# Order of the VectorEngine's row work (scaling, low parts, first weight's low part) in the prologue of `project`

A Trainium2 kernel in raw Bass, reviewed for correctness before it was run.

## The reference

~~~python
import numpy as np
import jax
import jax.numpy as jnp
def _softmax(x, axis=-1):
    return jax.nn.softmax(x, axis=axis)
def _gelu(x):
    return jax.nn.gelu(x, approximate=True)
def _silu(x):
    return jax.nn.silu(x)
def _sigmoid(x):
    return jax.nn.sigmoid(x)
def _layernorm(x, axis=-1, eps=1e-05):
    m = jnp.mean(x, axis=axis, keepdims=True)
    v = jnp.var(x, axis=axis, keepdims=True)
    return (x - m) / jnp.sqrt(v + eps)
def _scatter_add(tgt, idx, src, axis=0):
    return tgt.at[idx].add(src)
def _segment_sum(src, seg, n):
    return jax.ops.segment_sum(src, seg, n)
kernel_name = 'mk_xattn_ffn_d2_seqx_r2_418c9f'
def setup_inputs(seed: int=0):
    np.random.seed(seed)
    _w = jnp.asarray
    def _rec_inputs():
        import jax
        import jax.numpy as jnp
        _rk = jax.random.key(seed)
        x = -0.0002928 + 1 * jax.random.normal(jax.random.fold_in(_rk, 1), (8, 100, 512), jnp.float32)
        _lenS = 100 - jax.random.randint(jax.random.fold_in(_rk, 7), (8,), 0, max(1, 100 // 4) + 1, jnp.int32)
        _lenS2 = 722 - jax.random.randint(jax.random.fold_in(_rk, 8), (8,), 0, max(1, 722 // 4) + 1, jnp.int32)
        _ctx_1024P = jax.random.normal(jax.random.fold_in(_rk, 11), (8, 16, 512), jnp.float32)
        _ctx_1024c = jax.random.dirichlet(jax.random.fold_in(_rk, 511), 0.3 * jnp.ones((16,), jnp.float32), (8, 722))
        _ctx_1024t = jnp.einsum('bsk,bkd->bsd', _ctx_1024c, _ctx_1024P)
        _ctx_1024t = _ctx_1024t * jax.lax.rsqrt(jnp.mean(jnp.square(_ctx_1024t)) + 1e-12) * 0.953939
        ctx_1024 = -1.39393e-06 + 0.999914 * (_ctx_1024t + 0.3 * jax.random.normal(jax.random.fold_in(_rk, 611), (8, 722, 512), jnp.float32))
        return (x, ctx_1024)
    x, ctx_1024 = _rec_inputs()
    def _L0_xattn_setup():
        import jax, jax.numpy as jnp
        import numpy as np
        N_EMBD = 512
        N_HEADS = 16
        HEAD_DIM = N_EMBD // N_HEADS
        key = jax.random.key(seed)
        ks = jax.random.split(key, 12)
        B, T, S, C = (2, 1024, 1024, N_EMBD)
        std = 1.0 / np.sqrt(C)
        inp = {'x': jax.random.normal(ks[0], (B, T, C), dtype=jnp.float32), 'context': jax.random.normal(ks[1], (B, S, C), dtype=jnp.float32), 'q_w': jax.random.uniform(ks[2], (C, C), minval=-std, maxval=std, dtype=jnp.float32), 'q_b': jax.random.uniform(ks[3], (C,), minval=-std, maxval=std, dtype=jnp.float32), 'k_w': jax.random.uniform(ks[4], (C, C), minval=-std, maxval=std, dtype=jnp.float32), 'k_b': jax.random.uniform(ks[5], (C,), minval=-std, maxval=std, dtype=jnp.float32), 'v_w': jax.random.uniform(ks[6], (C, C), minval=-std, maxval=std, dtype=jnp.float32), 'v_b': jax.random.uniform(ks[7], (C,), minval=-std, maxval=std, dtype=jnp.float32), 'o_w': jax.random.uniform(ks[8], (C, C), minval=-std, maxval=std, dtype=jnp.float32), 'o_b': jax.random.uniform(ks[9], (C,), minval=-std, maxval=std, dtype=jnp.float32)}
        return inp
    _L0_xattn_all = _L0_xattn_setup()
    _L0_xattn_in = {k: v for k, v in _L0_xattn_all.items() if k in ('q_w', 'q_b', 'k_w', 'k_b', 'v_w', 'v_b', 'o_w', 'o_b')}
    del _L0_xattn_all
    def _L0_ffn_setup():
        import jax, jax.numpy as jnp
        import numpy as np
        D = 512
        E = 8
        K = 2
        DF = 2048
        B, S = (2, 1024)
        EPS_LN = 1e-05
        EPS_TOPK = 1e-08
        def _xavier(key, shape, fan_in, fan_out, dtype=jnp.float32):
            bound = float(np.sqrt(6.0 / (fan_in + fan_out)))
            return jax.random.uniform(key, shape, dtype, -bound, bound)
        key = jax.random.key(seed)
        kx, kg, k1, k2 = jax.random.split(key, 4)
        return {'x': jax.random.normal(kx, (B, S, D), jnp.float32), 'gamma': jnp.ones((D,), jnp.float32), 'beta': jnp.zeros((D,), jnp.float32), 'Wg': _xavier(kg, (E, D), D, E), 'bg': jnp.zeros((E,), jnp.float32), 'W1': _xavier(k1, (E, DF, D), D, DF), 'b1': jnp.zeros((E, DF), jnp.float32), 'W2': _xavier(k2, (E, D, DF), DF, D), 'b2': jnp.zeros((E, D), jnp.float32)}
    _L0_ffn_all = _L0_ffn_setup()
    _L0_ffn_in = {k: v for k, v in _L0_ffn_all.items() if k in ('gamma', 'beta', 'Wg', 'bg', 'W1', 'b1', 'W2', 'b2')}
    del _L0_ffn_all
    def _L1_xattn_setup():
        import jax, jax.numpy as jnp
        import numpy as np
        DIM = 512
        HEADS = 16
        DIM_HEAD = 64
        INNER = HEADS * DIM_HEAD
        EPS = 1e-05
        def _split_heads(t):
            b, n, _ = t.shape
            return t.reshape(b, n, HEADS, DIM_HEAD).transpose(0, 2, 1, 3)
        key = jax.random.key(seed)
        ks = jax.random.split(key, 9)
        b, n, m = (2, 1024, 128)
        s = DIM ** (-0.5)
        return {'x': jax.random.normal(ks[0], (b, n, DIM), jnp.float32), 'memories': jax.random.normal(ks[1], (b, m, DIM), jnp.float32), 'ln_g': jnp.ones((DIM,), jnp.float32), 'ln_b': jnp.zeros((DIM,), jnp.float32), 'Wq': jax.random.normal(ks[2], (DIM, INNER), jnp.float32) * s, 'Wkv': jax.random.normal(ks[3], (DIM, 2 * INNER), jnp.float32) * s, 'Wm': jax.random.normal(ks[4], (DIM, INNER), jnp.float32) * s, 'Wo': jax.random.normal(ks[5], (INNER, DIM), jnp.float32) * s, 'bo': jnp.zeros((DIM,), jnp.float32)}
    _L1_xattn_all = _L1_xattn_setup()
    _L1_xattn_in = {k: v for k, v in _L1_xattn_all.items() if k in ('ln_g', 'ln_b', 'Wq', 'Wkv', 'Wm', 'Wo', 'bo')}
    del _L1_xattn_all
    def _L1_ffn_setup():
        import jax, jax.numpy as jnp
        import numpy as np
        D_MODEL = 512
        D_FFN = 1024
        N_EXPERTS = 8
        TOP_K = 2
        B, S = (2, 1024)
        LN_EPS = 1e-05
        key = jax.random.key(seed)
        ks = jax.random.split(key, 6)
        scale = 0.02
        x = jax.random.normal(ks[0], (B, S, D_MODEL), dtype=jnp.float32)
        w_router = jax.random.normal(ks[1], (N_EXPERTS, D_MODEL), dtype=jnp.float32) * scale
        w_gate = jax.random.normal(ks[2], (N_EXPERTS, D_FFN, D_MODEL), dtype=jnp.float32) * scale
        w_up = jax.random.normal(ks[3], (N_EXPERTS, D_FFN, D_MODEL), dtype=jnp.float32) * scale
        w_down = jax.random.normal(ks[4], (N_EXPERTS, D_MODEL, D_FFN), dtype=jnp.float32) * scale
        ln_gamma = jnp.ones((D_MODEL,), dtype=jnp.float32)
        ln_beta = jnp.zeros((D_MODEL,), dtype=jnp.float32)
        return {'x': x, 'w_router': w_router, 'w_gate': w_gate, 'w_up': w_up, 'w_down': w_down, 'ln_gamma': ln_gamma, 'ln_beta': ln_beta}
    _L1_ffn_all = _L1_ffn_setup()
    _L1_ffn_in = {k: v for k, v in _L1_ffn_all.items() if k in ('w_router', 'w_gate', 'w_up', 'w_down', 'ln_gamma', 'ln_beta')}
    del _L1_ffn_all
    return {'x': x, 'ctx_1024': ctx_1024, 'L0_xattn_q_w': _L0_xattn_in['q_w'], 'L0_xattn_q_b': _L0_xattn_in['q_b'], 'L0_xattn_k_w': _L0_xattn_in['k_w'], 'L0_xattn_k_b': _L0_xattn_in['k_b'], 'L0_xattn_v_w': _L0_xattn_in['v_w'], 'L0_xattn_v_b': _L0_xattn_in['v_b'], 'L0_xattn_o_w': _L0_xattn_in['o_w'], 'L0_xattn_o_b': _L0_xattn_in['o_b'], 'L0_ffn_gamma': _L0_ffn_in['gamma'], 'L0_ffn_beta': _L0_ffn_in['beta'], 'L0_ffn_Wg': _L0_ffn_in['Wg'], 'L0_ffn_bg': _L0_ffn_in['bg'], 'L0_ffn_W1': _L0_ffn_in['W1'], 'L0_ffn_b1': _L0_ffn_in['b1'], 'L0_ffn_W2': _L0_ffn_in['W2'], 'L0_ffn_b2': _L0_ffn_in['b2'], 'L1_xattn_ln_g': _L1_xattn_in['ln_g'], 'L1_xattn_ln_b': _L1_xattn_in['ln_b'], 'L1_xattn_Wq': _L1_xattn_in['Wq'], 'L1_xattn_Wkv': _L1_xattn_in['Wkv'], 'L1_xattn_Wm': _L1_xattn_in['Wm'], 'L1_xattn_Wo': _L1_xattn_in['Wo'], 'L1_xattn_bo': _L1_xattn_in['bo'], 'L1_ffn_w_router': _L1_ffn_in['w_router'], 'L1_ffn_w_gate': _L1_ffn_in['w_gate'], 'L1_ffn_w_up': _L1_ffn_in['w_up'], 'L1_ffn_w_down': _L1_ffn_in['w_down'], 'L1_ffn_ln_gamma': _L1_ffn_in['ln_gamma'], 'L1_ffn_ln_beta': _L1_ffn_in['ln_beta']}
def reference(x, ctx_1024, L0_xattn_q_w, L0_xattn_q_b, L0_xattn_k_w, L0_xattn_k_b, L0_xattn_v_w, L0_xattn_v_b, L0_xattn_o_w, L0_xattn_o_b, L0_ffn_gamma, L0_ffn_beta, L0_ffn_Wg, L0_ffn_bg, L0_ffn_W1, L0_ffn_b1, L0_ffn_W2, L0_ffn_b2, L1_xattn_ln_g, L1_xattn_ln_b, L1_xattn_Wq, L1_xattn_Wkv, L1_xattn_Wm, L1_xattn_Wo, L1_xattn_bo, L1_ffn_w_router, L1_ffn_w_gate, L1_ffn_w_up, L1_ffn_w_down, L1_ffn_ln_gamma, L1_ffn_ln_beta):
    import jax
    import jax.numpy as jnp
    def _L0_xattn_ref(x, context, q_w, q_b, k_w, k_b, v_w, v_b, o_w, o_b):
        import jax, jax.numpy as jnp
        import numpy as np
        N_EMBD = 512
        N_HEADS = 16
        HEAD_DIM = N_EMBD // N_HEADS
        B, T, C = x.shape
        S = context.shape[1]
        H, D = (N_HEADS, HEAD_DIM)
        q = (x @ q_w + q_b).reshape(B, T, H, D).transpose(0, 2, 1, 3)
        k = (context @ k_w + k_b).reshape(B, S, H, D).transpose(0, 2, 1, 3)
        v = (context @ v_w + v_b).reshape(B, S, H, D).transpose(0, 2, 1, 3)
        att = jnp.einsum('bhtd,bhsd->bhts', q, k) / jnp.sqrt(jnp.float32(D))
        causal = jnp.tril(jnp.ones((T, S), dtype=bool))
        att = jnp.where(causal[None, None, :, :], att, -jnp.inf)
        att = jax.nn.softmax(att, axis=-1)
        y = jnp.einsum('bhts,bhsd->bhtd', att, v)
        y = y.transpose(0, 2, 1, 3).reshape(B, T, C)
        return y @ o_w + o_b
    def _L0_ffn_ref(x, gamma, beta, Wg, bg, W1, b1, W2, b2):
        import jax, jax.numpy as jnp
        import numpy as np
        D = 512
        E = 8
        K = 2
        DF = 2048
        B, S = (2, 1024)
        EPS_LN = 1e-05
        EPS_TOPK = 1e-08
        def _xavier(key, shape, fan_in, fan_out, dtype=jnp.float32):
            bound = float(np.sqrt(6.0 / (fan_in + fan_out)))
            return jax.random.uniform(key, shape, dtype, -bound, bound)
        b, s, d = x.shape
        mu = jnp.mean(x, axis=-1, keepdims=True)
        var = jnp.mean((x - mu) ** 2, axis=-1, keepdims=True)
        xn = (x - mu) / jnp.sqrt(var + EPS_LN) * gamma + beta
        xf = xn.reshape(-1, d)
        logits = xf @ Wg.T + bg
        probs = jax.nn.softmax(logits, axis=-1)
        tp, ti = jax.lax.top_k(probs, K)
        tp = tp / (jnp.sum(tp, axis=-1, keepdims=True) + EPS_TOPK)
        w = jnp.sum(jax.nn.one_hot(ti, E, dtype=xf.dtype) * tp[..., None], axis=1)
        h = jax.nn.gelu(jnp.einsum('td,efd->tef', xf, W1) + b1, approximate=False)
        y = jnp.einsum('tef,edf->ted', h, W2) + b2
        out = jnp.einsum('ted,te->td', y, w)
        return x + out.reshape(b, s, d)
    def _L1_xattn_ref(x, memories, ln_g, ln_b, Wq, Wkv, Wm, Wo, bo):
        import jax, jax.numpy as jnp
        import numpy as np
        DIM = 512
        HEADS = 16
        DIM_HEAD = 64
        INNER = HEADS * DIM_HEAD
        EPS = 1e-05
        def _split_heads(t):
            b, n, _ = t.shape
            return t.reshape(b, n, HEADS, DIM_HEAD).transpose(0, 2, 1, 3)
        mu = jnp.mean(x, axis=-1, keepdims=True)
        var = jnp.mean(jnp.square(x - mu), axis=-1, keepdims=True)
        xn = (x - mu) * jax.lax.rsqrt(var + EPS) * ln_g + ln_b
        q = _split_heads(xn @ Wq)
        kv = xn @ Wkv
        k = _split_heads(kv[..., :INNER])
        v = _split_heads(kv[..., INNER:])
        mem = _split_heads(memories @ Wm)
        k = jnp.concatenate([k, mem], axis=2)
        v = jnp.concatenate([v, mem], axis=2)
        scale = DIM_HEAD ** (-0.5)
        dots = jnp.einsum('bhid,bhjd->bhij', q, k) * scale
        attn = jax.nn.softmax(dots, axis=-1)
        out = jnp.einsum('bhij,bhjd->bhid', attn, v)
        b, h, n, d = out.shape
        out = out.transpose(0, 2, 1, 3).reshape(b, n, h * d)
        return out @ Wo + bo
    def _L1_ffn_ref(x, w_router, w_gate, w_up, w_down, ln_gamma, ln_beta):
        import jax, jax.numpy as jnp
        import numpy as np
        D_MODEL = 512
        D_FFN = 1024
        N_EXPERTS = 8
        TOP_K = 2
        B, S = (2, 1024)
        LN_EPS = 1e-05
        logits = jnp.einsum('bsd,ed->bse', x, w_router)
        top_vals, top_idx = jax.lax.top_k(logits, TOP_K)
        rw = jax.nn.softmax(top_vals, axis=-1)
        gate = jnp.einsum('bsd,efd->ebsf', x, w_gate)
        up = jnp.einsum('bsd,efd->ebsf', x, w_up)
        h = jax.nn.silu(gate) * up
        y = jnp.einsum('ebsf,edf->bsed', h, w_down)
        sel = jnp.take_along_axis(y, top_idx[..., None], axis=2)
        out = jnp.sum(rw[..., None] * sel, axis=2)
        mu = jnp.mean(out, axis=-1, keepdims=True)
        var = jnp.mean(jnp.square(out - mu), axis=-1, keepdims=True)
        out = (out - mu) * jax.lax.rsqrt(var + LN_EPS)
        return out * ln_gamma + ln_beta
    x = x + _L0_xattn_ref(_layernorm(x, axis=-1), ctx_1024, L0_xattn_q_w, L0_xattn_q_b, L0_xattn_k_w, L0_xattn_k_b, L0_xattn_v_w, L0_xattn_v_b, L0_xattn_o_w, L0_xattn_o_b)
    x = x + _L0_ffn_ref(_layernorm(x, axis=-1), L0_ffn_gamma, L0_ffn_beta, L0_ffn_Wg, L0_ffn_bg, L0_ffn_W1, L0_ffn_b1, L0_ffn_W2, L0_ffn_b2)
    x = x + _L1_xattn_ref(_layernorm(x, axis=-1), ctx_1024, L1_xattn_ln_g, L1_xattn_ln_b, L1_xattn_Wq, L1_xattn_Wkv, L1_xattn_Wm, L1_xattn_Wo, L1_xattn_bo)
    x = x + _L1_ffn_ref(_layernorm(x, axis=-1), L1_ffn_w_router, L1_ffn_w_gate, L1_ffn_w_up, L1_ffn_w_down, L1_ffn_ln_gamma, L1_ffn_ln_beta)
    return x
_drawn_inputs = setup_inputs
def setup_inputs(seed=0):
    import zlib
    import numpy as np
    out = dict(_drawn_inputs(seed))
    spreads = {'L0_ffn_gamma': (1.0, 0.2),
     'L0_ffn_beta': (0.0, 0.1),
     'L0_ffn_bg': (0.0, 0.1),
     'L0_ffn_b1': (0.0, 0.1),
     'L0_ffn_b2': (0.0, 0.1),
     'L1_xattn_ln_g': (1.0, 0.2),
     'L1_xattn_ln_b': (0.0, 0.1),
     'L1_xattn_bo': (0.0, 0.1),
     'L1_ffn_ln_gamma': (1.0, 0.2),
     'L1_ffn_ln_beta': (0.0, 0.1)}
    factors = {'L0_xattn_q_b': 5.116, 'L0_xattn_k_b': 8.0}
    for name, (base, spread) in spreads.items():
        noise = np.random.default_rng([zlib.crc32(name.encode()), seed]).standard_normal(out[name].shape)
        drawn = base * np.exp(spread * noise) if base else spread * noise
        out[name] = jnp.asarray(drawn.astype(out[name].dtype))
    for name, factor in factors.items():
        out[name] = (out[name] * factor).astype(out[name].dtype)
    return out
~~~

## The kernel before

This version deadlocked:

~~~text
DeadlockException: Deadlock detected!
simulate(): machine quiescent with 19 timeline(s) still parked — deadlock:
  core 0 I-2831: parked on SemWait { wait: SyncWait { sync_type: semaphore, id: 119, ant_name: Some("p_lo_done"), wait_mode: sem_ge_imm, wait_value: Some(3), wait_reg: None }, receive_overhead_ns: 0 }
  core 0 I-2845: parked on SemWait { wait: SyncWait { sync_type: semaphore, id: 122, ant_name: Some("p_staged_lo"), wait_mode: sem_ge_imm, wait_value: Some(8), wait_reg: None }, receive_overhead_ns: 8 }
  core 0 I-2947: parked on SemWait { wait: SyncWait { sync_type: semaphore, id: 109, ant_name: Some("p_xl"), wait_mode: sem_ge_imm, wait_value: Some(4), wait_reg: None }, receive_overhead_ns: 12 }
  core 0 I-3658: parked on SemWait { wait: SyncWait { sync_type: semaphore, id: 104, ant_name: Some("p_transposed"), wait_mode: sem_ge_imm, wait_value: Some(5), wait_reg: None }, receive_overhead_ns: 7 }
  core 0 I-3659: parked on DeviceAcquire { device: Engine { engine: DVE, component: WAIT_STAGE }, role: OTHER, parts: DeviceParts { mask: 65535, mode: 0 } }
  core 0 I-3661: parked on DeviceAcquire { device: Engine { engine: DVE, component: WAIT_STAGE }, role: OTHER, parts: DeviceParts { mask: 65535, mode: 0 } }
  core 0 I-3663: parked on DeviceAcquire { device: Engine { engine: DVE, component: WAIT_STAGE }, role: OTHER, parts: DeviceParts { mask: 65535, mode: 0 } }
[cut]
~~~

Parts that the change does not touch are left out, as marked.

~~~python
from contextlib import ExitStack
import numpy as np
import concourse.bass as bass
from concourse import mybir
F32 = mybir.dt.float32
F32R = mybir.dt.float32r
I32 = mybir.dt.int32
U32 = mybir.dt.uint32
ALU = mybir.AluOpType
ACT = mybir.ActivationFunctionType
AX = mybir.AxisListType.X
B, T, D, S = 8, 100, 512, 722
DC = D // 128
E = 8
CAP = 256
PASSES = (2 * B * T + E * (CAP - 1)) // CAP
LEAST = -(-2 * B * T // CAP)
H0, HD0 = 16, 32
H1, HD1 = 16, 64
INNER = H1 * HD1
IC = INNER // 128
KEYS = T + S
HALF = KEYS // 2
SHALF = S // 2
MB = [(T + 128 * i, min(128, KEYS - T - 128 * i)) for i in range(-(-S // 128))]
KB1 = [(0, T)] + MB
EPS = 1e-5
NEG = -1.0e30
# ... lines 29 to 39 left out
class Core:
    def __init__(self, nc, ctx, a):
        self.nc, self.ctx, self.a, self.sems = nc, ctx, a, []
        self.ps = ctx.enter_context(nc.psum_tensor("banks", [128, 8, 512], F32))
# ... lines 44 to 51 left out
        self.rows = nc.dram_tensor("slot_rows", ((PASSES + 1) * CAP, D), F32, kind="Internal").ap()
        self.outs = nc.dram_tensor("slot_outs", (PASSES * CAP, D), F32, kind="Internal").ap()
    def sb(self, ctx, name, shape, dt=F32):
        return ctx.enter_context(self.nc.sbuf_tensor(name, shape, dt))
    def sem(self, name):
        self.sems.append(self.nc.alloc_semaphore(name=name))
# ... lines 58 to 83 left out
def attention_0(k):
    nc, a, ps = k.nc, k.a, k.ps
    with ExitStack() as c:
# ... lines 87 to 98 left out
        P = [k.sb(c, f"a0_P{u}", [T, H0, T]) for u in range(2)]
        PT = [k.sb(c, f"a0_PT{u}", [T, H0, T]) for u in range(2)]
# ... lines 101 to 109 left out
        FIRST = 2
# ... lines 111 to 122 left out
        AHEAD = 2
# ... lines 124 to 134 left out
        with nc.Block() as block:
# ... lines 136 to 281 left out
            def _(dve):
# ... lines 283 to 291 left out
                HEAD, STEP = 2, 4
# ... lines 293 to 395 left out
def route(k, layer, rows):
    nc, a, ps = k.nc, k.a, k.ps
    L = f"r{layer}_"
# ... lines 399 to 591 left out
def experts(k, layer, rows_in, s1=None):
    nc, a, ps = k.nc, k.a, k.ps
    L = f"e{layer}_"
    gated = layer == 1
    FG = 2 if gated else 4
    NB = 4 * FG
    ups = ["wgate", "wup"] if gated else ["w1"]
    CH = len(ups) + 1
    OUT = CH - 1
    Q = FG * CH
    RAW = Q // 2
    USED = 8
    LAG = 3
    with ExitStack() as c:
# ... lines 606 to 635 left out
        with nc.Block() as block:
# ... lines 637 to 738 left out
            def _(dve):
# ... lines 740 to 754 left out
                def rows(j):
# ... lines 756 to 763 left out
                    ins.then_inc(xf_v, 1)
                def rows_low(j):
                    dve.wait_ge(xh_done, j + 1)
                    nc.vector.tensor_tensor(xl[:], xf[:], xh[:].bitcast(F32), ALU.subtract).then_inc(xl_done, 1)
                for i in range(CH):
                    low(0, 0, i)
                rows(0)
                rows_low(0)
                with dve.Fori(0, n) as j:
                    for kb in range(NB):
# ... lines 774 to 785 left out
                        if kb == NB - 3:
                            rows(j + 1)
                    rows_low(j + 1)
                    dve.wait_ge(out_done, NB * j + USED + NB)
                    dve.wait_ge(y_free, j + 1)
# ... lines 791 to 844 left out
def combine(k, layer):
    nc, a, ps = k.nc, k.a, k.ps
    L = f"c{layer}_"
    EARLY = B - 2
# ... lines 849 to 911 left out
                for b in range(B):
                    for j in range(2):
                        ins = nc.vector.tensor_scalar(dg[:, j, b, 0:T], k.ident[0:T, 0:T], k.wt[:, j, b:b + 1], None,
                                                      ALU.mult)
                    ins.then_inc(dr, 1)
                if layer == 0:
                    dve.wait_ge(wt, 1)
                    for g in range(2):
                        ins = nc.vector.tensor_copy(dT[:, 4 * g:4 * g + 4, :].rearrange("p b t -> p (b t)"),
                                                    ps[0:T + E, g, 0:4 * T])
                    ins.then_inc(wc, 1)
                if layer == 0:
                    for b in range(B):
                        dve.wait_ge(added, b + 1)
                        own.link(nc.vector.tensor_tensor(k.x[:, b, :], k.x[:, b, :], ps[0:T, b, :], ALU.add))
                        nc.vector.bn_stats(k.st[:, b, :], k.x[:, b, :])
                else:
                    dve.wait_ge(c_in, 32)
                    for b in range(B):
                        own.note(nc.vector.tensor_tensor(k.x[:, b, :], k.x[:, b, :], lb[:], ALU.add))
                    for n, part in enumerate((slice(0, EARLY), slice(EARLY, B))):
                        for b in range(B)[part]:
                            dve.wait_ge(added, b + 1)
                            own.link(nc.vector.bn_stats(k.st[:, b, :], ps[0:T, b, :]))
                            own.link(nc.vector.bn_aggr(mv[:, b, :], k.st[:, b, :]))
                            own.note(nc.vector.scalar_tensor_tensor(out=z[:, b, :], in0=ps[0:T, b, :],
                                                                    scalar=mv[:, b, 0:1], in1=lg[:],
                                                                    op0=ALU.subtract, op1=ALU.mult))
                        own.settle()
                        nc.vector.tensor_scalar(rs[:, part], mv[:, part, 1], EPS, None, ALU.add).then_inc(va, 1)
                    for b in range(B):
                        dve.wait_ge(ri, 1 if b < EARLY else 2)
                        nc.vector.scalar_tensor_tensor(out=k.x[:, b, :], in0=z[:, b, :], scalar=rs[:, b:b + 1],
                                                       in1=k.x[:, b, :], op0=ALU.mult, op1=ALU.add).then_inc(fin, 1)
class Attention1:
    AHEAD = 2
    def __init__(self, k, ctx):
        nc = k.nc
        self.q = nc.dram_tensor("own_q", (2, B, 128, IC, T), F32, kind="Internal").ap()
        self.kk = nc.dram_tensor("own_k", (2, B, 128, IC, T), F32, kind="Internal").ap()
        self.v = nc.dram_tensor("own_v", (B, T, INNER), F32, kind="Internal").ap()
        self.wo = k.sb(ctx, "a1_wo", [128, IC, D])
        self.gam = k.sb(ctx, "a1_gam", [128, DC])
        self.bet = k.sb(ctx, "a1_bet", [128, DC])
    def context_weights(self, k, ctx):
        self.wm = [k.sb(ctx, f"a1_wm{n}", [128, DC, INNER], F32R) for n in range(2)]
        self.craw = [k.sb(ctx, f"a1_craw{u}", [128, DC, 128]) for u in range(3)]
    def ahead(self, n):
        return self.wo[:, 4 * n:4 * n + 4, :]
    @staticmethod
    def chunk(a, n):
        w, first = [(a["Wq"], 0), (a["Wkv"], 0), (a["Wkv"], INNER), (a["Wm"], 0)][n // 2]
        first += 512 * (n % 2)
        return w[:, first:first + 512].rearrange("(c p) n -> p c n", p=128)
def project(k, s1):
    nc, a, ps = k.nc, k.a, k.ps
    N = 4 * T
    with ExitStack() as c:
        CHUNKS = 8
        later = [k.sb(c, f"p_raw{n}", [128, DC, 512]) for n in range(4)]
        raw = [s1.ahead(n) if n < s1.AHEAD else later[n % 4][:] for n in range(CHUNKS)]
        hi = [k.sb(c, f"p_hi{u}", [128, DC, 512], F32R) for u in range(2)]
        lo = [k.sb(c, f"p_lo{u}", [128, DC, 512], F32R) for u in range(2)]
        xn = [k.sb(c, f"p_xn{u}", [T, D]) for u in range(2)]
        xf = k.sb(c, "p_xf", [128, DC, B * T])
        xh = k.sb(c, "p_xh", [128, DC, B * T], F32R)
        xl = k.sb(c, "p_xl", [128, DC, B * T], F32R)
        sth = [k.sb(c, f"p_sth{u}", [128, 4, 4, T], F32R) for u in range(2)]
        stl = [k.sb(c, f"p_stl{u}", [128, 4, 4, T], F32R) for u in range(2)]
        vst = [k.sb(c, f"p_vst{u}", [T, 512]) for u in range(2)]
        scale = (HD1 ** -0.5, 1.0)
        mv = k.sb(c, "p_mv", [T, B, 2])
        rs = k.sb(c, "p_rs", [T, B])
        rs2 = k.sb(c, "p_rs2", [T, B])
        va, ri, own_v = k.sem("p_variance"), k.sem("p_rstd"), k.sem("p_dve_own")
        xn_r, t_done = k.sem("p_xn_ready"), k.sem("p_transposed")
        xf_v, ctx_in = k.sem("p_xf_dve"), k.sem("p_ctx_in")
        xf_r, xh_r, xl_r = k.sem("p_xf"), k.sem("p_xh"), k.sem("p_xl")
        w_in = [k.sem(f"p_w_in{n}") for n in range(8)]
        hi_done, lo_done = k.sem("p_hi_done"), k.sem("p_lo_done")
        pj, st_hi, st_lo = k.sem("p_projected"), k.sem("p_staged_hi"), k.sem("p_staged_lo")
        st_out, st_free = k.sem("p_stored"), k.sem("p_stage_free")
        v_st, v_out = [k.sem(f"p_v_staged{u}") for u in range(2)], [k.sem(f"p_v_stored{u}") for u in range(2)]
        def row_bank(b, cc):
            return 4 + 2 * (b % 2) + cc // 2
        def out_of(t, pair, i, half):
            return t[pair, 4 * half:4 * half + 4, :, 4 * i:4 * i + 4, :].rearrange("b p m t -> p b (m t)")
        with nc.Block() as block:
            @block.sync
            def _(sp):
                sp.sem_inc(st_free, 2)
                for n in range(s1.AHEAD, CHUNKS):
                    if n >= s1.AHEAD + 4:
                        sp.wait_ge(lo_done, n - 3)
                    sp.dma_start(raw[n], s1.chunk(a, n)).then_inc(w_in[n], 16)
                for nb in range(3):
                    sp.dma_start(s1.craw[nb][:], a["ctxT"][0].rearrange("(c p) s -> p c s", p=128)
                                 [:, :, 128 * nb:128 * nb + 128]).then_inc(ctx_in, 16)
                sp.wait_ge(ctx_in, 48)
            @block.gpsimd
            def _(pool):
                root(k, pool, rs[:], va, ri, 1)
                root(k, pool, rs2[:], va, ri, 2)
                for t, n in ((s1.q, 0), (s1.kk, 1)):
                    for i in range(2):
                        for half in range(2):
                            g = 4 * n + 2 * i + half
                            pool.wait_ge(st_lo, 4 * g + 4 + 4)
                            for pair, tile in ((0, sth), (1, stl)):
                                pool.dma_start(out_of(t, pair, i, half),
                                               tile[half][:].bitcast(F32).rearrange("p b m t -> p b (m t)"))\
                                    .then_inc(st_out, 16)
                            pool.wait_ge(st_out, 32 * (g + 1))
                            pool.sem_inc(st_free, 1)
                for n in range(2):
                    for b in range(B):
                        u = b % 2
                        pool.wait_ge(v_st[u], 4 * n + b // 2 + 1)
                        pool.dma_start(s1.v[b][:, 512 * n:512 * n + 512], vst[u][:]).then_inc(v_out[u], 16)
                for u in range(2):
                    pool.wait_ge(v_out[u], 16 * B)
            @block.tensor
            def _(pe):
                pe.sem_inc(pj, 8)
                def turn(b):
                    pe.wait_ge(xn_r, b + 1)
                    if b >= 2:
                        pe.wait_ge(xf_r, b - 1)
                        pe.wait_ge(xf_v, b - 1)
                    for cc in range(DC):
                        mm = nc.tensor.transpose(ps[:, row_bank(b, cc), T * cc:T * cc + T],
                                                 xn[b % 2][:, 128 * cc:128 * cc + 128], k.ident[0:T, 0:T])
                    mm.then_inc(t_done, 1)
                for b in range(4):
                    turn(b)
                for t in range(2):
                    for i in range(2):
                        pe.wait_ge(lo_done, 2 * t + i + 1)
                        for half in range(2):
                            if t == 0 and i == 0:
                                pe.wait_ge(xl_r, 4 * half + 4)
                            for m in range(4):
                                job = 8 * i + 4 * half + m
                                pe.wait_ge(st_lo, 16 * t + job + 1)
                                terms = [(w, x, cc) for cc in range(DC)
                                         for w, x in ((hi[i], xh), (hi[i], xl), (lo[i], xh))]
                                for n, (w, x, cc) in enumerate(terms):
                                    mm = nc.tensor.matmul(ps[:, m, 0:N], w[:, cc, 128 * m:128 * m + 128],
                                                          x[:, cc, N * half:N * half + N],
                                                          start=n == 0, stop=n == len(terms) - 1)
                                mm.then_inc(pj, 1)
                                if t == 0 and job < 4:
                                    turn(4 + job)
                for n in range(2):
                    pe.wait_ge(lo_done, 4 + n + 1)
                    for b in range(B):
                        if n == 0 and b < 4:
                            pe.wait_ge(st_lo, 4 + 32 - 3 + b)
                        else:
                            pe.wait_ge(v_st[b % 2], 4 * n + b // 2 - 1)
                        terms = [(x, w, cc) for cc in range(DC)
                                 for x, w in ((xh, hi[n]), (xh, lo[n]), (xl, hi[n]))]
                        for q, (x, w, cc) in enumerate(terms):
                            mm = nc.tensor.matmul(ps[0:T, b % 4, :], x[:, cc, T * b:T * b + T], w[:, cc, :],
                                                  start=q == 0, stop=q == len(terms) - 1)
                        mm.then_inc(pj, 1)
            def staged_v(eng, copy, u):
                def run(n):
                    for b in range(u, B, 2):
                        eng.wait_ge(pj, 8 + 32 + 8 * n + b + 1)
                        if 4 * n + b // 2 >= 1:
                            eng.wait_ge(v_out[u], 16 * (4 * n + b // 2))
                        copy(vst[u][:], ps[0:T, b % 4, :]).then_inc(v_st[u], 1)
                return run
            @block.vector
            def _(dve):
                own = Steps(dve, own_v)
                dve.sem_inc(st_lo, 4)
                aggregate(k, own, k.st, mv, rs, va)
                dve.wait_ge(ri, 1)
                double_norm(k, dve, own, mv, rs, rs2, va, ri)
                def low_of(n, dst, top):
                    dve.wait_ge(hi_done, n + 1)
                    nc.vector.tensor_tensor(dst, raw[n],
                                            top.bitcast(F32), ALU.subtract).then_inc(lo_done, 1)
                def rows_low(b):
                    dve.wait_ge(xh_r, b + 1)
                    nc.vector.tensor_tensor(xl[:, :, T * b:T * b + T], xf[:, :, T * b:T * b + T],
                                            xh[:, :, T * b:T * b + T].bitcast(F32), ALU.subtract).then_inc(xl_r, 1)
                def rows_scaled(b):
                    dve.wait_ge(t_done, b + 1)
                    for cc in range(DC // 2, DC):
                        ins = nc.vector.tensor_scalar(xf[:, cc, T * b:T * b + T], ps[:, row_bank(b, cc), T * cc:T * cc + T],
                                                      s1.gam[:, cc:cc + 1], s1.bet[:, cc:cc + 1], ALU.mult, ALU.add)
                    ins.then_inc(xf_v, 1)
                for b in range(B):
                    if b >= 2:
                        dve.wait_ge(t_done, b - 1)
                    nc.vector.tensor_scalar(xn[b % 2][:], k.x[:, b, :], mv[:, b, 0:1], rs2[:, b:b + 1],
                                            ALU.subtract, ALU.mult).then_inc(xn_r, 1)
                    if b >= 1:
                        rows_scaled(b - 1)
                    if b >= 2:
                        rows_low(b - 2)
                    if b == 4:
                        low_of(0, lo[0][:], hi[0][:])
                rows_scaled(B - 1)
                rows_low(B - 2)
                rows_low(B - 1)
                for t in range(2):
                    for i in range(2):
                        for half in range(2):
                            for m in range(4):
                                job = 8 * i + 4 * half + m
                                dve.wait_ge(st_hi, 16 * t + job + 1)
                                nc.vector.scalar_tensor_tensor(
                                    out=stl[half][:, :, m, :], in0=ps[:, m, 0:N].rearrange("p (b t) -> p b t", t=T),
                                    scalar=scale[t], in1=sth[half][:, :, m, :].bitcast(F32),
                                    op0=ALU.mult, op1=ALU.subtract).then_inc(st_lo, 1)
                            if half == 0:
                                if i == 0:
                                    low_of(2 * t + 1, lo[1][:], hi[1][:])
                                else:
                                    low_of(2 * t + 2, lo[0][:], hi[0][:])
                run = staged_v(dve, nc.vector.tensor_copy, 1)
                low_of(5, lo[1][:], hi[1][:])
                low_of(6, s1.wm[1][:, :, 0:512], s1.wm[0][:, :, 0:512])
                run(0)
                low_of(7, s1.wm[1][:, :, 512:1024], s1.wm[0][:, :, 512:1024])
                run(1)
            @block.scalar
            def _(act):
                for b in range(B):
                    act.wait_ge(t_done, b + 1)
                    for cc in range(DC // 2):
                        ins = nc.scalar.activation(xf[:, cc, T * b:T * b + T], ps[:, row_bank(b, cc), T * cc:T * cc + T],
                                                   ACT.Identity, bias=s1.bet[:, cc:cc + 1], scale=s1.gam[:, cc:cc + 1])
                    ins.then_inc(xf_r, 1)
                    act.wait_ge(xf_r, b + 1)
                    act.wait_ge(xf_v, b + 1)
                    nc.scalar.copy(xh[:, :, T * b:T * b + T], xf[:, :, T * b:T * b + T]).then_inc(xh_r, 1)
                    if b == 0:
                        nc.scalar.copy(hi[0][:], raw[0]).then_inc(hi_done, 1)
                def high(n, dst):
                    if n >= s1.AHEAD:
                        act.wait_ge(w_in[n], 16)
                    nc.scalar.copy(dst, raw[n]).then_inc(hi_done, 1)
                for t in range(2):
                    for i in range(2):
                        for half in range(2):
                            act.wait_ge(st_free, 4 * t + 2 * i + half + 1)
                            for m in range(4):
                                job = 8 * i + 4 * half + m
                                act.wait_ge(pj, 16 * t + job + 8 + 1)
                                nc.scalar.activation(sth[half][:, :, m, :], ps[:, m, 0:N].rearrange("p (b t) -> p b t", t=T),
                                                     ACT.Identity, scale=scale[t]).then_inc(st_hi, 1)
                            if half == 0:
                                if i == 0:
                                    act.wait_ge(pj, 16 * t + 8)
                                    high(2 * t + 1, hi[1][:])
                                else:
                                    act.wait_ge(pj, 16 * t + 16)
                                    high(2 * t + 2, hi[0][:])
                run = staged_v(act, nc.scalar.copy, 0)
                act.wait_ge(pj, 8 + 32)
                high(5, hi[1][:])
                high(6, s1.wm[0][:, :, 0:512])
                run(0)
                high(7, s1.wm[0][:, :, 512:1024])
                run(1)
def after(eng, sem, n):
    if type(n) is not int or n > 0:
        eng.wait_ge(sem, n)
def attend(k, s1):
    nc, a, ps = k.nc, k.a, k.ps
    NB = len(MB)
    NV = 2 * NB
    ORDER = [(0, 0), (1, 0), (0, 1), (1, 1)] + [(nb, g) for nb in range(2, NB) for g in range(2)]
    FINAL = [max(n for n in range(NV) if ORDER[n][0] == nb) for nb in range(NB)]
    MIDDLE = {0: 0, 1: 2, 2: 3, 3: 5, 4: 7, 5: 9, 6: 11}
    END = {0: 1, 2: 4, 3: 6, 4: 8, 5: 10}
    SPLIT = {0: (1, 2), 1: (1, 3), 2: (1, 4), 3: (1, 5), 6: (2, 0), 7: (2, 1)}
    WIDE = [(0, 512), (512, KEYS - 512)]
    SLOTS = 4
    assert KEYS - 512 >= 256 and len(MIDDLE) + len(END) == NV
    with ExitStack() as c:
        craw = s1.craw
        ch = [k.sb(c, f"a1_ch{u}", [128, DC, 128], F32R) for u in range(3)]
        cl = [k.sb(c, f"a1_cl{u}", [128, DC, 128], F32R) for u in range(3)]
        qD = [k.sb(c, f"a1_qD{u}", [128, 2, 2, T], F32R) for u in range(SLOTS)]
        kT = [k.sb(c, f"a1_kT{u}", [128, 2, KEYS], F32R) for u in range(SLOTS)]
        v = [k.sb(c, f"a1_v{u}", [128, len(KB1), INNER]) for u in range(2)]
        P = [k.sb(c, f"a1_P{u}", [T, KEYS]) for u in range(4)]
        PT = [k.sb(c, f"a1_PT{u}", [128, len(KB1), T]) for u in range(4)]
        yT = k.sb(c, "a1_yT", [128, IC, T])
        bo = k.sb(c, "a1_bo", [T, D])
        nmax = k.sb(c, "a1_nmax", [T, H1])
        sums = k.sb(c, "a1_sums", [T, H1])
        rinv = k.sb(c, "a1_rinv", [T, H1])
        made = k.sem("a1_const")
        craw_in = [k.sem(f"a1_craw_in{u}") for u in range(3)]
        ch_done, cl_done = k.sem("a1_ch_done"), k.sem("a1_cl_done")
        qk_in = [k.sem(f"a1_qk_in{u}") for u in range(SLOTS)]
        v_in = [k.sem(f"a1_v_in{u}") for u in range(2)]
        val, val_v, val_a = k.sem("a1_values"), k.sem("a1_values_dve"), k.sem("a1_values_act")
        tk, th, tl = k.sem("a1_keys_turned"), k.sem("a1_keys_hi"), k.sem("a1_keys_lo")
        sc, nm, ex = k.sem("a1_scores"), k.sem("a1_max"), k.sem("a1_exp")
        ri, pn, pt = k.sem("a1_rinv"), k.sem("a1_prob"), k.sem("a1_prob_turned")
        pt_v, pt_a = k.sem("a1_probT_dve"), k.sem("a1_probT_act")
        yd, ys = k.sem("a1_y"), k.sem("a1_yT_ready")
        o_in = k.sem("a1_o_in")
        od, os_, own_v = k.sem("a1_o"), k.sem("a1_added"), k.sem("a1_dve_own")
        def two_banks(n):
            return ps[:, n:n + 2, :].rearrange("p a n -> p (a n)")
        def over_steps(eng, step):
            def body(b, u, left):
                for m in range(2, IC):
                    step(b, u, m, left)
                for m in range(2):
                    step(b + 1, 1 - u, m, left - 1 if left < 2 else 2 if type(b) is not int else B - 2 - b)
            for m in range(2):
                step(0, 0, m, 2)
            with eng.Fori(0, (B - 2) // 2) as i:
                body(2 * i, 0, 2)
                body(2 * i + 1, 1, 2)
            body(B - 2, 0, 1)
            body(B - 1, 1, 0)
        def exists(p):
            return type(p) is not int or 0 <= p < B * IC
        with nc.Block() as block:
            @block.sync
            def _(sp):
                def context(b, nb):
                    b, nb = b + nb // NB, nb % NB
                    if type(b) is int and b >= B:
                        return
                    first, size = MB[nb][0] - T, MB[nb][1]
                    after(sp, cl_done, NB * b + nb - 2)
                    src = a["ctxT"][bass.ds(b, 1)].rearrange("b (c p) s -> p (b c) s", p=128)
                    sp.dma_start(craw[nb % 3][:, :, 0:size], src[:, :, first:first + size])\
                        .then_inc(craw_in[nb % 3], 16)
                def own(b, m):
                    b, m = b + m // IC, m % IC
                    if not exists(IC * b + m):
                        return
                    s = m % SLOTS
                    after(sp, sc, 2 * (IC * b + m - SLOTS + 1))
                    for two in range(2):
                        r = slice(64 * two, 64 * two + 64)
                        sp.dma_start(qD[s][r, :, two, :].bitcast(F32),
                                     s1.q[:, bass.ds(b, 1), r, m, :].rearrange("n b p t -> p (n b) t"))\
                            .then_inc(qk_in[s], 16)
                    sp.dma_start(kT[s][:, :, 0:T].bitcast(F32),
                                 s1.kk[:, bass.ds(b, 1), :, m, :].rearrange("n b p t -> p (n b) t"))\
                        .then_inc(qk_in[s], 16)
                def own_values(b, u):
                    after(sp, yd, IC * (b - 1))
                    sp.dma_start(v[u][0:T, 0, :], s1.v[bass.ds(b, 1)].rearrange("b t n -> t (b n)"))\
                        .then_inc(v_in[u], 16)
                for u in range(3):
                    sp.sem_inc(craw_in[u], 16)
                sp.wait_ge(made, SLOTS)
                for m in range(SLOTS - 1):
                    own(0, m)
                own_values(0, 0)
                own_values(1, 1)
                sp.dma_start(s1.wo[:], a["Wo"].rearrange("(c p) n -> p c n", p=128)).then_inc(o_in, 16)
                sp.dma_start(bo[:], a["bo"].partition_broadcast(T)).then_inc(o_in, 16)
                for nb in range(3, NB + 4):
                    context(0, nb)
                def step(b, u, m, left):
                    if left >= 0:
                        own(b, m + SLOTS - 1)
                    if m in SPLIT and left >= SPLIT[m][0]:
                        context(b + SPLIT[m][0], SPLIT[m][1] + 2)
                    if m == 1 and left >= 1 and not (type(b) is int and b == 0):
                        own_values(b + 1, 1 - u)
                over_steps(sp, step)
            @block.gpsimd
            def _(pool):
                for s in range(SLOTS):
                    pool.memset(qD[s][:].bitcast(U32), 0).then_inc(made, 1)
            @block.tensor
            def _(pe):
                def values(b, n, bank):
                    nb, g = ORDER[n]
                    size = MB[nb][1]
                    pe.wait_ge(cl_done, NB * b + nb + 1)
                    terms = [(x, w, cc) for cc in range(DC) for x, w in
                             ((ch[nb % 3], s1.wm[0]), (ch[nb % 3], s1.wm[1]), (cl[nb % 3], s1.wm[0]))]
                    for t, (x, w, cc) in enumerate(terms):
                        mm = nc.tensor.matmul(ps[0:size, bank, :], x[:, cc, 0:size],
                                              w[:, cc, 512 * g:512 * g + 512],
                                              start=t == 0, stop=t == len(terms) - 1)
                    mm.then_inc(val, 1)
                def values_copied(b, n):
                    pe.wait_ge(val_v if n % 2 else val_a, NB * b + n // 2 + 1)
                def values_ahead(b, n):
                    if n == 0:
                        values_copied(b, NV - 1)
                    else:
                        values_copied(b + 1, n - 1)
                    if n == FINAL[0] + 1:
                        pe.wait_ge(os_, b + 1)
                    values(b + 1, n, 6)
                def keys(p, m, u):
                    after(pe, pt_v, 2 * p - 4)
                    after(pe, pt_a, 2 * p - 4)
# ... lines 1320 to 1576 left out
def kernel(**inputs):
# ... lines 1578 to 1581 left out
    a = {n: nc.dram_tensor(n, v.shape, F32, kind="ExternalInput").ap() for n, v in arrays.items()}
    a["out"] = nc.dram_tensor("out", (B, T, D), F32, kind="ExternalOutput").ap()
# ... lines 1584 to 1587 left out
~~~

## The change

The VectorEngine prologue of `project` feeds the TensorEngine with normalised rows, scales the transposed rows and makes the low halves for the split-precision matmuls. The TensorEngine issues its last four transposes between its first four projection jobs, so those jobs need the low halves of batches 0 to 3 and of weight chunk 0 early. The change makes each batch's low half before waiting for the next transpose, and takes weight chunk 0's low half one trip sooner. This should remove the reported deadlock and keep the overlap.

~~~diff
--- before.py
+++ after.py
@@ -1108,16 +1108,16 @@
                     if b >= 2:
                         dve.wait_ge(t_done, b - 1)
                     nc.vector.tensor_scalar(xn[b % 2][:], k.x[:, b, :], mv[:, b, 0:1], rs2[:, b:b + 1],
                                             ALU.subtract, ALU.mult).then_inc(xn_r, 1)
+                    if b >= 2:
+                        rows_low(b - 2)
                     if b >= 1:
                         rows_scaled(b - 1)
-                    if b >= 2:
-                        rows_low(b - 2)
-                    if b == 4:
+                    if b == 3:
                         low_of(0, lo[0][:], hi[0][:])
+                rows_low(B - 2)
                 rows_scaled(B - 1)
-                rows_low(B - 2)
                 rows_low(B - 1)
                 for t in range(2):
                     for i in range(2):
                         for half in range(2):
~~~

## The check

The check is the build for the chip, then a run in the instruction-level simulator with its race detector on. The run must end, and the outputs must be finite and agree with the reference within bounds. The ways it can end:

A. it passes
B. a data race: two accesses to the same memory (SBUF, PSUM or DRAM) that nothing orders, a PSUM bank conflict among them
C. a semaphore race: a wait that different increments can meet, or an increment or clear that is not ordered with a wait and can change what the wait sees
D. deadlock or hang: instructions wait on each other for ever, whether the build finds the cycle, the simulator stops, or the run times out
E. NaN or inf turns up in an output or on the way
F. wrong values: finite, but they differ from the reference by more than the check allows
G. a read of memory that was never written or still holds another tile's data, or an access out of bounds
H. the build refuses the kernel: no space, an operand or instruction that the hardware rules do not allow, or a check of the builder such as low-precision accumulation
I. the chip stops the program with an error

## The review, before the run

**The old cycle.** PE runs `turn(0)` to `turn(3)`, then waits for `lo_done >= 1` and `xl_r >= 4`, and reaches `turn(4)` only after job 0. In the old order, DVE trip b=5 ran `rows_scaled(4)` (wait `t_done >= 5`) with only `rows_low(0..2)` done, so `xl_r` was 3. That matches the parked waits `p_xl` 4 and `p_transposed` 5.

**The new order, trip by trip (riskiest place).**
- b=1: `rows_scaled(0)` needs `t_done` 1.
- b=2: `rows_low(0)` needs `xh_r` 1. ACT gives it after `xf_v` 1, from b=1. Then `rows_scaled(1)` needs `t_done` 2.
- b=3: `rows_low(1)`, then `rows_scaled(2)` needs `t_done` 3. `turn(2)` needs `xf_r` and `xf_v` at 1, which hold. `low_of(0)` needs `hi_done` 1, which ACT posts in its own trip 0. `lo_done` is 1.
- b=4: `rows_low(2)` makes `xl_r` 3. `rows_scaled(3)` needs `t_done` 4, and `turn(3)` needs `xn_r` 4 and `xf_v` 2. Both hold.
- b=5: `rows_low(3)` needs `xh_r` 4, hence `xf_v` 4 from b=4. `xl_r` becomes 4 before `rows_scaled(4)` waits for `t_done` 5. PE passes both waits, runs job 0 (`st_lo` starts at 4) and issues `turn(4)` with `xn_r >= 5` and `xf_v >= 3`.
- b=6 and b=7: `rows_low(4)` and `rows_low(5)` use `xf_v` 5 and 6 from the trip before. `turn(5)` and `turn(6)` follow jobs 1 and 2, whose `st_lo` waits are 2 and 3.
- Tail: `rows_low(6)` needs `xf_v` 7, already posted. `rows_scaled(7)` needs `turn(7)` after job 3, with `st_lo >= 4` and `xn_r` 8. `rows_low(7)` makes `xl_r` 8 for half 1.

**Buffers in the prologue.**
- `xn[b % 2]` is rewritten after `t_done >= b - 1`, so `turn(b-2)` has read it.
- `xf` halves are disjoint between ACT and DVE. ACT waits for both `xf_r` and `xf_v` before `xh`, and `rows_low` waits for `xh_r`, so moving it is safe.
- `lo[0]` has no earlier reader in this block. PE's `lo_done` wait also orders `hi[0]`, through `hi_done`.
- Transposes use banks 4 to 7. `turn(b)` waits for batch b-2's reads on both engines. ACT reads bank 4 or 6 and DVE reads 5 or 7. Jobs use banks 0 to 3.

**Code the stopped run never completed.**
- Job J's wait `st_lo >= J + 1`, with 4 pre-posted, means job J-4 has been staged, which is the same bank. DVE follows ACT on a bank through `st_hi`.
- `hi[1]` is rewritten after `pj >= 16t + 8`, and `hi[0]` after `16t + 16`. With 8 pre-posted these cover exactly the last jobs using each. Chunk 5 waits for 40, which is all 32 jobs.
- `raw[6]` and `raw[7]` reuse `later[2]` and `later[3]` after `lo_done` 3 and 4.
- Pool's wait is `4g + 8`, 36 at g=7, and `st_lo` ends at 4 + 32 = 36. `st_free` starts at 2, and Pool's first increment depends through `st_lo` and `st_hi` on ACT passing SP's increment, so the two sources are ordered.
- Value jobs: `st_lo >= 33 + b` covers job 28 + b. For b >= 4, `v_st >= 4n + b//2 - 1` covers the copy four jobs earlier. At n=1, b=0 it is 3, which covers b=4 of n=0.
- Each `v_out[u]` receives 8 stores, 128 in all, equal to `16 * B`. Each staging write waits for the preceding store.

**Hardware rules and numerics.** No operand, shape or dtype changes. The Trainium skill's PSUM page treats engines touching one bank and quadrant together as an error, and the waits above keep them apart. The arithmetic is the same in another order. Every slice of `xl` is written before PE reads it.

**Least trust.** The handover at b=5 has no slack by design, but its values close. The remaining doubt is code not shown, mainly the rest of `attend`, and the loading of `s1.ahead(0)` and `s1.ahead(1)`, which `project` reads without a wait. The change touches neither.

Chances: A 0.83, B 0.04, C 0.02, D 0.04, E 0.01, F 0.04, G 0.01, H 0.005, I 0.005.

Forecast: A.

## The result

The version passed the check.

## Why

**The cycle that was broken.** In code order, PE's projection loop puts `pe.wait_ge(xl_r, 4 * half + 4)` before job 0, and `turn(4 + job)` after it. In the version before, DVE's trip b=5 ran `rows_scaled(4)` before `rows_low(3)`. DVE there waited for `t_done` 5, which `turn(4)` posts. PE waited for `xl_r` 4, which `rows_low(3)` posts, and only 3 had been posted by trips 2 to 4.

The dump shows waits on `p_xl` 4 and `p_transposed` 5, with DVE instructions queued behind. Two other printed waits follow from this one by count. `p_lo_done` 3 is SP's wait for n=6, and `p_staged_lo` 8 is Pool's first store wait.

**Why the new order closes.** In trip b=5, `rows_low(3)` now comes first. It needs `xh_r` 4. ACT posts that after `act.wait_ge(xf_v, b + 1)` with b=3, and DVE posted `xf_v` 4 in trip b=4 through `rows_scaled(3)`. So `xl_r` reaches 4 before DVE waits for `t_done` 5. PE then runs job 0 on the pre-posted `st_lo` count and issues `turn(4)`.

**How far the row work may move.** Pulling it one batch further, `rows_low(b - 1)` ahead of `rows_scaled(b - 1)`, would hang DVE on itself. At b=1 it would wait for `xh_r` 1, which needs `xf_v` 1 from the call just below (not run).

**The rest of the transposes.** Jobs 0 to 3 need no staged result, because `dve.sem_inc(st_lo, 4)` covers `st_lo` 1 to 4. Job 4 needs a staging step that DVE reaches only after the whole prologue. `turn(7)` is issued after job 3, before job 4. Delaying the turns by one job would put `turn(7)` behind that staging while DVE waited for `t_done` 8: a new cycle (not run).

**What the other edits do.** `low_of(0, ...)` at b=3 needs only `hi_done` 1. By count, b=4 would still come before the wait at b=5, so this move alone does not break the cycle. At b=5, after `rows_scaled(4)`, it would withhold `lo_done` 1 from PE and hang. The tail move is not needed for progress either, since half 1 wants `xl_r` 8 only after `turn(7)`. None of these variants was run.

**Data ordering.** `rows_low` reads `xf` halves written by ACT and DVE. Its `xh_r` wait follows ACT's waits on both `xf_r` and `xf_v`, wherever the call stands. Half 0 reads columns 0 to 399 of `xl`; later `rows_low` calls write from column 400. `xn[b % 2]` is rewritten after `t_done >= b - 1`, and each bank of 4 to 7 is retransposed after both readers' counts.

**What is not settled.** The three edits were run together, so no run separates them. Neither run shows timing. The first dump is cut and names no engine for the parked `p_transposed` wait; that ACT also waits for 5 there is read from the code.

## On a chip

The pass does not show that real engine timing or float32r rounding matches the simulator; nothing shown measures either for this kernel. The Trainium skill's page "VectorE: DVE Perf Modes" warns that a VectorEngine read of data the engine has just written can be stale on silicon when no semaphore stands between them; for `xf`, the code has one in `dve.wait_ge(xh_r, b + 1)`.

## The review in hindsight

The forecast was right. The deciding step was the line for b=5: "`xl_r` becomes 4 before `rows_scaled(4)` waits for `t_done` 5". The review first matched the parked values 4 and 5 to the old order. It then followed `xh_r` 4 back to `xf_v` 4 from the trip before, which showed that the moved call did not wait on something below it.

It also went on into the code past the old stop, the 32 staged jobs and the value jobs, which a stopped run could not vouch for. Those counts hold: 36 for Pool's last wait, `33 + b` for the first four value jobs, and 3 for the first job of the second chunk.

One gap is real but small. The review's line for b=5 names the move that removes the cycle, but the review did not say that the other two edits are not needed for that. Counting shows that only `rows_low(3)` before `rows_scaled(4)` is needed. The earlier `low_of(0, ...)` and the tail order change when work happens, not whether it can.

## What to carry to other kernels

When a hang is fixed by reordering one engine's stream, find the trip where the cycle closed and show that the moved post now precedes the wait. Then trace the moved call's own wait back to a post that already lies above it, since moving one step too far can make an engine wait on itself. Afterwards count the waits beyond the point where the old run stopped, because that run says nothing about them.
